# A change to a kernel

A Trainium2 kernel in raw Bass for eight cores. Each change is traced through the code before it is run; then its result is given, and at the end why.

## The inputs

From the reference program:

~~~python
kernel_name = 'mk_sandwich_d1_jaxref_1024_6b09c0'
def setup_inputs(seed: int = 0):
    np.random.seed(seed)
    _w = jnp.asarray
    def _L0_attn_setup():
        import jax, jax.numpy as jnp
        import numpy as np
        import math
        DIM_EMB = 1024
        KSQRT = math.sqrt(DIM_EMB)
        key = jax.random.key(seed)
        ks = jax.random.split(key, 7)
        b, t, e, d = (4, 4096, DIM_EMB, 1024)
        s = 1.0 / math.sqrt(e)
        return {'x': jax.random.normal(ks[0], (b, t, e), dtype=jnp.float32), 'Wq': jax.random.normal(ks[1], (d, e), dtype=jnp.float32) * s, 'bq': jax.random.normal(ks[2], (d,), dtype=jnp.float32) * s, 'Wk': jax.random.normal(ks[3], (d, e), dtype=jnp.float32) * s, 'bk': jax.random.normal(ks[4], (d,), dtype=jnp.float32) * s, 'Wv': jax.random.normal(ks[5], (d, e), dtype=jnp.float32) * s, 'bv': jax.random.normal(ks[6], (d,), dtype=jnp.float32) * s}
    _L0_attn_in = _L0_attn_setup()
    def _L0_ffn_setup():
        import jax, jax.numpy as jnp
        import numpy as np
        QB = 127.0
        EPS = 1e-05
        def _ste(x, q):
            return x + jax.lax.stop_gradient(q - x)
        def bitlinear(x, W, b):
            w_scale = jnp.clip(jnp.mean(jnp.abs(W)), EPS, None)
            Wq = _ste(W, jnp.clip(jnp.round(W / w_scale), -1.0, 1.0) * w_scale)
            x_scale = jnp.clip(jnp.max(jnp.abs(x), axis=-1, keepdims=True), EPS, None)
            xq = _ste(x, jnp.clip(jnp.round(x * (QB / x_scale)), -QB - 1.0, QB) * (x_scale / QB))
            return jnp.einsum('bnd,hd->bnh', xq, Wq) + b
        key = jax.random.key(seed)
        k0, k1, k2 = jax.random.split(key, 3)
        B, N, D = (8, 4096, 1024)
        H = int(D * 4.0)
        x = jax.random.normal(k0, (B, N, D), dtype=jnp.float32)
        W1 = jax.random.normal(k1, (H, D), dtype=jnp.float32) * 0.02
        b1 = jnp.zeros((H,), dtype=jnp.float32)
        W2 = jax.random.normal(k2, (D, H), dtype=jnp.float32) * 0.02
        b2 = jnp.zeros((D,), dtype=jnp.float32)
        return {'x': x, 'W1': W1, 'b1': b1, 'W2': W2, 'b2': b2}
    _L0_ffn_in = _L0_ffn_setup()
    _d = {
        "L0_attn_x": _L0_attn_in["x"],
        "L0_attn_Wq": _L0_attn_in["Wq"],
        "L0_attn_bq": _L0_attn_in["bq"],
        "L0_attn_Wk": _L0_attn_in["Wk"],
        "L0_attn_bk": _L0_attn_in["bk"],
        "L0_attn_Wv": _L0_attn_in["Wv"],
        "L0_attn_bv": _L0_attn_in["bv"],
        "L0_ffn_W1": _L0_ffn_in["W1"],
        "L0_ffn_b1": _L0_ffn_in["b1"],
        "L0_ffn_W2": _L0_ffn_in["W2"],
        "L0_ffn_b2": _L0_ffn_in["b2"],
    }
    _x0 = _d["L0_attn_x"]
    _d["L0_attn_x"] = jax.random.normal(jax.random.fold_in(jax.random.key(seed), 1), (1, 16384, 1024), dtype=_x0.dtype)
    del _x0
    return _d
~~~

## The kernel

This version passes the check below. Parts that the changes do not touch are left out, as marked.

~~~python
import numpy as np
from contextlib import ExitStack
import concourse.bass as bass
import concourse.mybir as mybir
from concourse.bass_utils import run_bass_kernel_spmd
F32 = mybir.dt.float32
F16 = mybir.dt.float16
BF16 = mybir.dt.bfloat16
F8 = mybir.dt.float8e4
AF = mybir.ActivationFunctionType
ALU = mybir.AluOpType
AX = mybir.AxisListType.X
P = 128
E = 1024
# ... lines 15 to 17 left out
QOWN = S_TOT // NCORES
EC = E // P
HC = H // P
NT_OWN = QOWN // P
# ... lines 22 to 27 left out
KIB = 1024
A11, A12, A21, A22, S1, S2, S4 = 0, 4, 8, 12, 16, 20, 24
# ... lines 30 to 35 stand in the diff
    if k < 0:
        return range(0)
    return range(min(64, k * 5 // 2), min(64, (k + 1) * 5 // 2))
def own(n):
    return 8 * (n // 8) + (n % 8) // 2 + 4 * (n % 2)
def build_program():
# ... lines 42 to 53 left out
    y_out = nc.dram_tensor("y_out", [QOWN, E], F32, kind="ExternalOutput").ap()
# ... lines 55 to 60 left out
    with ExitStack() as ctx:
# ... lines 62 to 77 left out
        def at(name, shape, dtype, off):
            return nc.alloc_sbuf_tensor_at(name, list(shape), dtype,
                                           offset=off).ap()
        R_K = [0, 0]
        R_K[0] = region(28 * KIB)
        R_G = region(4 * KIB)
        R_X = region(16 * KIB)
        R_K[1] = region(28 * KIB)
        R_Q = region(28 * KIB)
        R_Z = region(32 * KIB)
        R_V = region(40 * KIB)
# ... lines 89 to 92 left out
        R_N = region(2 * KIB)
# ... lines 94 to 102 left out
        vb = at("vb", [P, VRING, E], F16, R_V)
# ... lines 104 to 109 left out
              for i in range(2)]
        wst = [at(f"wst{i}", [P, E], F32, R_X + (4 + 4 * i) * KIB)
# ... lines 112 to 120 stand in the diff
        wk_f = [at(f"wk_f{i}", [P, 2, E], F32, o) for i, o in enumerate(
            (R_Q + 20 * KIB, R_K[0] + 16 * KIB, R_P, R_V + 24 * KIB))]
        wq_b = at("wq_b", [P, EC, E], BF16, R_Z)
# ... lines 124 to 131 stand in the diff
        w2 = at("w2", [P, HC, E], F8, R_K[1])
        b1 = at("b1", [P, H], F32, R_Q + 4 * KIB)
        x2 = [at(f"x2_{i}", [P, E], F32, R_Q + (20 + 4 * i) * KIB)
              for i in range(2)]
        x2 += [at(f"x2_{i + 2}", [P, E], F32, R_V + 4 * KIB * i)
               for i in range(3)]
        ob = [at("ob0", [P, E], F32, R_V + 12 * KIB),
              at("ob1", [P, E], F32, R_V + 32 * KIB)]
        zl = [at(f"zl{i}", [P, E], F16, R_V + (16 + 2 * i) * KIB)
              for i in range(2)]
        zb = [at(f"zb{i}", [P, E], F32, R_C + 4 * KIB * i) for i in range(2)]
        bv = at("bv", [P, E], F32, R_V + 20 * KIB)
        b2 = at("b2", [P, E], F32, R_V + 24 * KIB)
# ... lines 145 to 164 left out
        bqb = at("bqb", [P, EC], BF16, region(2 * EC))
# ... lines 166 to 168 left out
        fsq = cols("fsq", [16])
# ... lines 170 to 195 left out
        f_st = cols("f_st", [3, 2, 6])
        f_mv = cols("f_mv", [3, 2])
        f_ve = cols("f_ve", [3])
        f_nm = cols("f_nm", [3])
        f_rs = cols("f_rs", [3])
        f_nb = cols("f_nb", [3])
# ... lines 202 to 207 left out
        s2 = cols("s2", [4])
# ... lines 209 to 211 left out
        Z = [ps_a.enter_context(nc.psum_tensor(f"Z{i}", [P, 512], F32))
             for i in range(3)]
        tb = ps_a.enter_context(nc.psum_tensor("tb", [P, EC, P], F16))
        ps_a.close()
        ps_b = ExitStack()
        mb = [ps_b.enter_context(nc.psum_tensor(f"mb{i}", [P, 512], F32))
# ... lines 218 to 220 left out
        gb = [ps_c.enter_context(nc.psum_tensor(f"gb{i}", [P, 512], F32))
              for i in range(4)]
        ts = [ps_c.enter_context(nc.psum_tensor(f"ts{i}", [P, EC, P], F16))
# ... lines 224 to 227 left out
        dn = ps_d.enter_context(nc.psum_tensor("dn", [P, E], F32))
        up = [ps_d.enter_context(nc.psum_tensor(f"up{i}", [P, 512], F32))
              for i in range(3)]
        ps_d.close()
        def sem(name):
            return ctx.enter_context(nc.semaphore(name))
        g_self = sem("g_self")
        g_bq = sem("g_bq")
        g_id = sem("g_id")
# ... lines 237 to 239 left out
        wq_ct = sem("wq_ct")
        wk_ct = sem("wk_ct")
        m_mm = sem("m_mm")
        m_cpd = sem("m_cpd")
        m_cpa = sem("m_cpa")
# ... lines 245 to 250 stand in the diff
        g_sc = sem("g_sc")
        t0_mm = sem("t0_mm")
# ... lines 253 to 294 left out
        ws_cp = sem("ws_cp")
        ws_ok = sem("ws_ok")
# ... lines 297 to 303 stand in the diff
        b1_ld = sem("b1_ld")
        bb_ld = sem("bb_ld")
# ... lines 306 to 309 left out
        d_f = [sem(f"d_f{k}") for k in "bco"]
        g_f = [sem(f"g_f{k}") for k in "bco"]
        a_n2 = sem("a_n2")
        g_x2 = sem("g_x2")
# ... lines 314 to 320 left out
        d_cm = sem("d_cm")
        a_hq = sem("a_hq")
        dn_ck = sem("dn_ck")
# ... lines 324 to 329 stand in the diff
        def landed(n, ring):
            return 16 * (n // ring + 1)
# ... lines 332 to 336 left out
        def w_dst(w):
            if w < 32:
                c, q = w // 4, w % 4
                return w1_scr[c][:, q * E:(q + 1) * E]
            return w2_scr[w - 32]
# ... lines 342 to 371 left out
        def m_rows(e_):
            return m_lo[:, e_, :] if e_ < 4 else m_hi[:, e_ - 4, :]
        with nc.Block() as block:
            @block.gpsimd
            def _(g):
# ... lines 377 to 382 left out
                g.memset(ident[:], 0.0).then_inc(g_id, 1)
# ... lines 384 to 389 left out
                g.tensor_scalar(out=bqb[:], in0=bqc[:], scalar1=1.0,
                                scalar2=0.0, op0=ALU.mult, op1=ALU.add
                                ).then_inc(g_bq, 1)
                g.wait_ge(g_id, 1)
                g.affine_select(out=ident[:], in_=ident[:],
                                compare_op=ALU.not_equal, fill=1.0, base=0,
                                pattern=[[-1, P]], channel_multiplier=1
                                ).then_inc(g_id, 1)
                n_g = [6]
                def done(ins):
                    ins.then_inc(g_self, 1)
                    n_g[0] += 1
                    g.wait_ge(g_self, n_g[0])
# ... lines 403 to 575 left out
                def ff_columns(k, n):
                    g.wait_ge(d_f[k], n + 1)
# ... lines 578 to 587 left out
                    g.tensor_tensor(out=f_nb[:, k:k + 1],
                                    in0=f_nm[:, k:k + 1],
                                    in1=f_rs[:, k:k + 1], op=ALU.mult
                                    ).then_inc(g_f[k], 1)
                def add_x(t):
                    g.wait_ge(a_n2, t + 1)
                    g.wait_ge(xr_ld[t % 2], landed(t, 2))
                    if t >= 5:
                        g.wait_ge(y_st[t % 5], landed(t - 5, 5))
                    g.tensor_tensor(out=x2[t % 5][:], in0=zb[t % 2][:],
                                    in1=xr[t % 2][:], op=ALU.add
                                    ).then_inc(g_x2, 1)
                def add_y(t):
                    g.wait_ge(a_on, t + 1)
                    g.tensor_tensor(out=x2[t % 5][:], in0=ob[t % 2][:],
                                    in1=x2[t % 5][:], op=ALU.add
                                    ).then_inc(g_y, 1)
# ... lines 605 to 610 left out
                for t in range(NT_OWN + 2):
                    if t >= 2:
# ... lines 613 to 619 stand in the diff
                        add_x(t + 2)
            @block.sync
            def _(s):
                def load_x(p):
# ... lines 624 to 626 left out
                    elif p in (6, 7):
                        s.wait_ge(bq_mm, 1)
# ... lines 629 to 713 left out
                for u in range(NU):
# ... lines 715 to 726 left out
                    if 61 <= u < 65:
# ... lines 728 to 732 left out
                        s.dma_start(out=qa[:, pr, 0:16, :], in_=gq_scr[:, pr]
# ... lines 734 to 744 stand in the diff
                                        ).then_inc(w1_ld, 16)
# ... lines 746 to 753 left out
                for i in range(2):
                    s.dma_start(out=xr[i][:], in_=x_t[own(i)]
# ... lines 756 to 764 left out
                def load_xr(t):
                    s.wait_ge(g_x2, t - 1)
                    s.dma_start(out=xr[t % 2][:],
                                in_=x_t[own(t)]
                                ).then_inc(xr_ld[t % 2], 16)
                def store_y(t):
# ... lines 771 to 776 stand in the diff
                load_xr(2)
                store_zn(NU - 1, 0)
                store_zn(NU - 1, 1)
                for t in range(NT_OWN + 2):
                    if t + 3 < NT_OWN:
# ... lines 782 to 819 stand in the diff
                    if n >= 4 and n % 2 == 0:
                        pe.wait_ge(kc_d, n // 2 - 1)
                    elif n >= 4:
                        pe.wait_ge(kc_a, n // 2 - 1)
                    for c in range(EC):
                        mm = pe.transpose(ts[n % 4][:, c, :],
# ... lines 826 to 831 stand in the diff
                        pe.wait_ge(gt_d, n // 2 - 1)
# ... lines 833 to 837 left out
                    for e_ in range(EC):
                        mm = pe.matmul(gb[n % 4][:],
                                       m_rows(e_)[:, c * P:(c + 1) * P],
# ... lines 841 to 851 stand in the diff
                for n in range(6, 8):
                    own_keys(n)
                pe.wait_ge(d_fa, 1)
                for n in range(16):
                    query_rows(n)
                    if n >= 8:
                        own_keys(n)
                for n in range(16, 32):
                    query_rows(n)
                def product(bank, q, a, k, first, last):
                    for c in range(4):
                        mm = pe.matmul(bank[:], q[:, a + c, :], k[:, :, c, :],
# ... lines 864 to 867 left out
                def turn_tile(what, tile):
                    pe.wait_ge(a_tb, turn[what])
                    for c in range(EC):
                        mm = pe.transpose(tb[:, c, :],
                                          tile[:, c * P:(c + 1) * P],
                                          ident[:])
                    mm.then_inc(t_mm, 1)
# ... lines 875 to 925 left out
                def values(u, i, h):
# ... lines 927 to 938 left out
                    mm.then_inc(pv, 1)
# ... lines 940 to 962 left out
                def project(t):
# ... lines 964 to 974 left out
                    for h in range(2):
                        cs = slice(h * 512, h * 512 + 512)
                        for e_ in range(EC):
                            mm = pe.matmul(bank[:, cs], zt[t % 2][:, e_, :],
                                           wv[:, e_, cs], start=(e_ == 0),
                                           stop=(e_ == EC - 1))
                    mm.then_inc(pj_mm, 1)
# ... lines 982 to 984 left out
                def turn_h(t, k):
                    pe.wait_ge(a_hq, 4 * t + k + 1)
                    turn_tile(("h", t, k), hq[:, k * E:(k + 1) * E])
                def ff_up(t):
# ... lines 989 to 991 left out
                    for j in range(8):
# ... lines 993 to 997 left out
                        for e_ in range(EC):
                            mm = pe.matmul(up[n % 3][:], xqt[t % 2][:, e_, :],
                                           w1[:, e_, j * 512:(j + 1) * 512],
                                           start=(e_ == 0),
                                           stop=(e_ == EC - 1))
# ... lines 1003 to 1009 stand in the diff
                    elif k == 0:
# ... lines 1011 to 1017 stand in the diff
                                           stop=(c == HC - 1))
                    mm.then_inc(dn_ck, 1)
# ... lines 1020 to 1029 left out
                for t in range(NT_OWN + 1):
                    if t < NT_OWN:
                        ff_up(t)
                    else:
                        turn_h(t - 1, 0)
                        turn_h(t - 1, 1)
                    if 1 <= t and t + 2 < NT_OWN:
                        project(t + 2)
                    if t + 1 < NT_OWN:
                        turn_x(t + 1)
# ... lines 1040 to 1049 stand in the diff
                def done(ins):
                    ins.then_inc(d_self, 1)
                    n_v[0] += 1
                    v.wait_ge(d_self, n_v[0])
                def ln_tile(lp, i):
# ... lines 1055 to 1060 left out
                    v.bn_stats(out=bst[:, r, i, 0, :],
                               in_=xst[b][:, i, 0:512])
                    done(v.bn_stats(out=bst[:, r, i, 1, :],
                                    in_=xst[b][:, i, 512:1024]))
                    v.bn_aggr(out=mv[:, r, i, :], in_=bst[:, r, i, :, :]
                              ).then_inc(d_ln, 1)
# ... lines 1067 to 1087 stand in the diff
                                  ).then_inc(wq_ct, 1)
                def own_keys(n):
                    v.wait_ge(t0_mm, n + 1)
                    v.tensor_copy(out=kb[n // 8][:, n // 2 % 4, LO:LO + 8, :],
                                  in_=ts[n % 4][:]).then_inc(kc_d, 1)
                def query_rows(n):
# ... lines 1094 to 1099 left out
                    v.tensor_scalar(
                        out=qa[:, :, 8 * i + c, :] if n < 16 else gst[:, n % 8],
                        in0=gb[n % 4][:].rearrange("p (r t) -> p r t", r=4),
                        scalar1=gsc[:], scalar2=bqs[:, c:c + 1], op0=ALU.mult,
# ... lines 1104 to 1126 stand in the diff
                v.wait_ge(f_mm, 1)
                v.tensor_copy(out=fall[:], in_=gb[2][:, 0:2]
                              ).then_inc(d_fa, 1)
                own_keys(6)
                ln_pair(4)
                v.wait_ge(g_sc, 1)
                v.tensor_scalar(out=bqs[:], in0=bcol[:], scalar1=gsc[:],
                                scalar2=None, op0=ALU.mult).then_inc(bq_cp, 1)
# ... lines 1135 to 1143 left out
                def z_evict(u, i, h):
                    bb, pr = u // 4, u % 4
                    n = 4 * u + 2 * i + h
                    cs = slice(h * 512, h * 512 + 512)
# ... lines 1148 to 1162 left out
                    if bb % 16 == 15 and h == 1:
# ... lines 1164 to 1172 left out
                        v.tensor_scalar(
                            out=zn[bb // 16][i][:], in0=zs,
                            scalar1=linv[:, u % 4, i:i + 1], scalar2=None,
                            op0=ALU.mult).then_inc(d_zn[i], 1)
                def start_combine(u):
# ... lines 1178 to 1181 left out
                    v.tensor_tensor(out=u2[:], in0=p1s[:], in1=X[1][:],
                                    op=ALU.add).then_inc(d_u2, 1)
                    v.wait_ge(d_u2, u + 1)
                    v.wait_ge(prod_mm, prod(u, 5))
                    v.tensor_tensor(out=wb[:], in0=u2[:], in1=X[2][:],
                                    op=ALU.add).then_inc(d_w, 1)
# ... lines 1188 to 1191 left out
                    v.tensor_tensor(out=cb[1][:, hi], in0=wb[:], in1=X[3][:],
                                    op=ALU.add).then_inc(d_c22, 1)
# ... lines 1194 to 1196 left out
                    v.tensor_tensor(out=cb[0][:, hi], in0=wb[:], in1=X[1][:],
                                    op=ALU.add).then_inc(d_c12, 1)
# ... lines 1199 to 1204 left out
                    v.tensor_tensor(out=cb[1][:, 0:512], in0=u2[:],
                                    in1=X[3][:], op=ALU.add).then_inc(d_c21, 1)
# ... lines 1207 to 1272 left out
                def stats(k, src):
# ... lines 1274 to 1276 left out
                    v.bn_aggr(out=f_mv[:, k, :], in_=f_st[:, k, :, :]
                              ).then_inc(d_f[k], 1)
                def add_bv(t):
# ... lines 1280 to 1286 left out
                    v.tensor_tensor(out=zb[t % 2][:],
                                    in0=dn[:] if t == 1 else pj[:], in1=bv[:],
                                    op=ALU.add).then_inc(d_a, 1)
# ... lines 1290 to 1294 left out
                def stats_c(t):
                    v.wait_ge(g_x2, t + 1)
# ... lines 1297 to 1299 left out
                def quant_x(t):
                    c, c4 = slice(t % 2, t % 2 + 1), slice(t % 4, t % 4 + 1)
                    v.wait_ge(a_x3, t + 1)
                    done(v.reduce_max(out=xmx[:, c], in_=zb[t % 2][:],
                                       axis=AX, apply_absolute_value=True))
                    done(v.tensor_scalar_max(out=xmx[:, c], in0=xmx[:, c],
                                              scalar1=EPS))
                    v.tensor_tensor(out=s1[:, c4], in0=xmx[:, c],
                                    in1=dq[:, 0:1], op=ALU.mult)
                    done(v.reciprocal(out=xinv[:, c], in_=xmx[:, c]))
                    v.tensor_scalar(out=xinv[:, c], in0=xinv[:, c], scalar1=QB,
                                    scalar2=None, op0=ALU.mult
                                    ).then_inc(d_d, 1)
                def h_bias(t, j):
# ... lines 1314 to 1322 left out
                    v.scalar_tensor_tensor(
# ... lines 1324 to 1326 left out
                        op1=ALU.add).then_inc(d_hb, 1)
# ... lines 1328 to 1332 left out
                def quant_h(t):
# ... lines 1334 to 1341 left out
                    v.tensor_scalar(out=hinv[:, c], in0=hinv[:, c], scalar1=QB,
                                    scalar2=None, op0=ALU.mult
                                    ).then_inc(d_cm, 1)
                def out_bias(t):
                    v.wait_ge(dn_ck, 4 * t + 4)
                    if t >= 2:
                        v.wait_ge(g_y, t - 1)
                    v.wait_ge(d_cm, t + 1)
                    v.scalar_tensor_tensor(
                        out=ob[t % 2][:], in0=dn[:],
                        scalar=s2[:, t % 4:t % 4 + 1], in1=b2[:], op0=ALU.mult,
                        op1=ALU.add).then_inc(d_o, 1)
                    v.wait_ge(d_o, t + 1)
# ... lines 1355 to 1360 stand in the diff
                add_bv(1)
                stats_b(1)
                stats_c(0)
                z_evict(NU - 1, 0, 0)
                z_evict(NU - 1, 0, 1)
                quant_x(0)
# ... lines 1367 to 1379 stand in the diff
                        h_max(t, 0)
                    if t < NT_OWN:
# ... lines 1382 to 1388 stand in the diff
                        h_bias(t, 7)
                        h_max(t, 2)
                        h_max(t, 3)
                        quant_h(t)
# ... lines 1393 to 1398 stand in the diff
                    cs = slice(h * 512, h * 512 + 512)
# ... lines 1400 to 1422 stand in the diff
                    a.wait_ge(g_ln, p + 1)
                    if p >= 10:
# ... lines 1425 to 1427 left out
                    for i in range(2):
                        a.activation(out=vb[:, lo + i, :], in_=xst[b][:, i, :],
                                     func=AF.Identity,
                                     bias=lnb[:, r, i:i + 1],
                                     scale=rstd[:, r, i:i + 1]
                                     ).then_inc(a_xs, 1)
                def own_keys(n):
                    a.wait_ge(t0_mm, n + 1)
                    a.copy(out=kb[n // 8][:, n // 2 % 4, HI:HI + 8, :],
                           in_=ts[n % 4][:]).then_inc(kc_a, 1)
                def query_rows(n):
# ... lines 1439 to 1445 left out
                    a.activation(
                        out=qa[:, :, 8 * i + c, :] if n < 16 else gst[:, n % 8],
                        in_=gb[n % 4][:].rearrange("p (r t) -> p r t", r=4),
                        func=AF.Identity, scale=gsc[:], bias=bqs[:, c:c + 1]
# ... lines 1450 to 1467 stand in the diff
                    query_rows(n)
                    if n < 8:
                        normalise(4 + n // 2)
                    else:
                        own_keys(n)
# ... lines 1473 to 1480 left out
                def weight_abs(w):
                    a.wait_ge(wl_ld[w % 3], landed(w, 3))
                    a.activation(out=wst[w % 3][:], in_=wst[w % 3][:],
                                 func=AF.Abs, accum_out=asum[:, w:w + 1]
# ... lines 1485 to 1493 stand in the diff
                    a.wait_ge(t_mm, turn["p", u, i] + 1)
                    if u:
# ... lines 1496 to 1499 left out
                    a.copy(out=pt[i][:], in_=tb[:]).then_inc(a_tb, 1)
# ... lines 1501 to 1507 left out
                def turned_z(t):
# ... lines 1509 to 1514 left out
                    a.copy(out=zt[t % 2][:], in_=tb[:]).then_inc(a_tb, 1)
# ... lines 1516 to 1524 left out
                def turned_h(t, k):
                    a.wait_ge(t_mm, turn["h", t, k] + 1)
                    if t:
                        a.wait_ge(dn_ck, 4 * (t - 1) + k + 1)
# ... lines 1529 to 1531 left out
                for u in range(NU):
# ... lines 1533 to 1536 left out
                    a.copy(out=p1s[:], in_=X[0][:]).then_inc(a_p1, 1)
# ... lines 1538 to 1557 left out
                    for i in range(2):
# ... lines 1559 to 1563 left out
                        a.activation(out=pb[i][:], in_=cb[i][:], func=AF.Exp,
                                     bias=nbm[:, bb % 2, pr, i:i + 1],
                                     scale=sc[:],
                                     accum_out=rsum[:, u % 2, i:i + 1]
# ... lines 1568 to 1573 left out
                def norm_b(t):
                    a.wait_ge(g_f[0], t + 1)
                    a.activation(out=zb[t % 2][:], in_=zb[t % 2][:],
                                 func=AF.Identity, bias=f_nb[:, 0:1],
                                 scale=f_rs[:, 0:1]).then_inc(a_n2, 1)
                def norm_c(t):
                    a.wait_ge(g_f[1], t + 1)
                    a.activation(out=zb[t % 2][:], in_=x2[t % 5][:],
                                 func=AF.Identity, bias=f_nb[:, 1:2],
                                 scale=f_rs[:, 1:2]).then_inc(a_x3, 1)
                def norm_o(t):
                    a.wait_ge(g_f[2], t + 1)
# ... lines 1586 to 1591 stand in the diff
                        for i in range(2):
                            a.wait_ge(t_mm, turn["p", NU - 1, i] + 1)
                    if t >= 2:
                        a.wait_ge(t_mm, turn["x", t - 2] + 1)
                    a.activation(out=xq[t % 2][:], in_=zb[t % 2][:],
                                 func=AF.Identity, bias=c_round[:],
                                 scale=xinv[:, t % 2:t % 2 + 1]
# ... lines 1599 to 1604 left out
                def round_h(t, k):
                    if k == 0:
                        a.wait_ge(d_cm, t + 1)
                    if t:
                        a.wait_ge(t_mm, turn["h", t - 1, k] + 1)
                    a.activation(out=hq[:, k * E:(k + 1) * E],
                                 in_=hf[:, k * E:(k + 1) * E],
                                 func=AF.Identity, bias=c_round[:],
                                 scale=hinv[:, t % 2:t % 2 + 1]
# ... lines 1614 to 1619 left out
                turned_z(2)
# ... lines 1621 to 1627 stand in the diff
                            turned_h(t - 1, k)
                        if t == NT_OWN and k == 1:
                            norm_o(t - 2)
                        if t < NT_OWN:
                            gelu(t, k)
                        if k == 1 and t + 1 < NT_OWN:
                            norm_c(t + 1)
                        if k == 2 and t + 1 < NT_OWN:
                            round_x(t + 1)
                    if t + 1 < NT_OWN:
                        turned_x(t + 1)
                    if t < NT_OWN:
                        for k in range(4):
                            round_h(t, k)
                    if t + 3 < NT_OWN:
# ... lines 1643 to 1648 stand in the diff
           L0_attn_Wv, L0_attn_bv, L0_ffn_W1, L0_ffn_b1, L0_ffn_W2, L0_ffn_b2):
# ... lines 1650 to 1675 left out
~~~

## The check

Each version is built for the chip and then run in the instruction-level simulator with its race detector on. The run must end, and the outputs must be finite and agree with the reference within bounds. A version can fail by a data race, a semaphore race, a deadlock, NaN or inf, wrong values, a read of memory that it has not written, or a refusal by the build. The simulator fills memory that was never written with NaN and refuses most reads of bytes that still belong to an earlier tile.

## Change 1, to the kernel above

~~~diff
--- before.py
+++ after.py
@@ -30,6 +30,7 @@
 S3 = A21
 LO, HI, T1, T2, T3 = 0, 8, 16, 20, 24
 VRING = 20
+M_ORDER = (4, 5, 6, 7, 0, 1, 2, 3)
 FIRST_ABS, FIRST_TERN = 70, 97
 def pieces(first, u):
     k = u - first
@@ -112,9 +113,9 @@
                for i in range(3)]
         w16 = [at(f"w16{i}", [P, E], F16, o) for i, o in enumerate(
             (R_G, R_G + 2 * KIB, R_V + 38 * KIB))]
-        w8 = [at(f"w8{i}", [P, E], F8, R_V + (32 + i) * KIB) for i in range(2)]
+        w8 = [at(f"w8{i}", [P, E], F8, R_V + (32 + i) * KIB) for i in range(4)]
         zn = [[at(f"zn0{i}", [P, E], F16, R_X + 2 * KIB * i)
-               for i in range(2)],
+               for i in range(4)],
               [at("zn10", [P, E], F16, R_V + 38 * KIB),
                at("zn11", [P, E], F16, R_N)]]
         wq_f = at("wq_f", [P, EC, E], F32, R_K[1] + 16 * KIB)
@@ -124,8 +125,8 @@
         wk_b = at("wk_b", [P, EC, E], BF16, R_Z + 16 * KIB)
         m_lo = at("m_lo", [P, 4, E], BF16, R_V + 32 * KIB)
         m_hi = at("m_hi", [P, 4, E], BF16, R_C)
-        sq_d = at("sq_d", [P, 512], BF16, R_G)
-        sq_a = at("sq_a", [P, E], BF16, R_G + 2 * KIB)
+        sq_d = at("sq_d", [P, 4, 512], BF16, R_G)
+        sq_a = at("sq_a", [P, 512], BF16, R_N)
         gst = at("gst", [P, 8, 4, P], F16, R_P)
         w1 = at("w1", [P, EC, H], F8, R_K[0])
         wv = at("wv", [P, EC, E], BF16, R_X)
@@ -245,6 +246,7 @@
         bq_mm = sem("bq_mm")
         bq_cp = sem("bq_cp")
         a_sq = sem("a_sq")
+        d_sq = sem("d_sq")
         d_ft = sem("d_ft")
         f_mm = sem("f_mm")
         d_fa = sem("d_fa")
@@ -297,7 +299,7 @@
         d_rw = sem("d_rw")
         d_cl = sem("d_cl")
         a_w8 = sem("a_w8")
-        w8_st = [sem(f"w8_st{i}") for i in range(2)]
+        w8_st = [sem(f"w8_st{i}") for i in range(4)]
         wv_ld = sem("wv_ld")
         w1_ld = sem("w1_ld")
         w2_ld = sem("w2_ld")
@@ -324,6 +326,7 @@
         d_o = sem("d_o")
         a_on = sem("a_on")
         g_y = sem("g_y")
+        d_y = sem("d_y")
         y_st = [sem(f"y_st{i}") for i in range(5)]
         def prod(u, k):
             return 7 * u + (1, 6, 5, 7, 2, 3, 4).index(k) + 1
@@ -613,7 +616,7 @@
                         ff_columns(2, t - 2)
                     if t + 1 < NT_OWN:
                         ff_columns(1, t + 1)
-                    if t >= 2:
+                    if 2 <= t <= NT_OWN:
                         add_y(t - 2)
                     if t + 2 < NT_OWN:
                         ff_columns(0, t + 2)
@@ -734,11 +737,11 @@
                                     ).then_inc(q_ld[pr], 16)
                     for w in pieces(FIRST_TERN, u - 1):
                         s.wait_ge(a_w8, w + 1)
-                        s.dma_start(out=w_dst(w), in_=w8[w % 2][:]
-                                    ).then_inc(w8_st[w % 2], 16)
+                        s.dma_start(out=w_dst(w), in_=w8[w % 4][:]
+                                    ).then_inc(w8_st[w % 4], 16)
                     if u == 124:
-                        for i in range(2):
-                            s.wait_ge(w8_st[i], 16 * 32)
+                        for i in range(4):
+                            s.wait_ge(w8_st[i], 16 * 16)
                         s.wait_ge(prod_mm, prod(u - 1, 4))
                         for c in range(EC):
                             s.dma_start(out=w1[:, c, :], in_=w1_scr[c]
@@ -771,6 +774,14 @@
                     s.wait_ge(g_y, t + 1)
                     s.dma_start(out=y_out[own(t) * P:(own(t) + 1) * P, :],
                                 in_=x2[t % 5][:]).then_inc(y_st[t % 5], 16)
+                def store_last():
+                    t = NT_OWN - 1
+                    for h in range(2):
+                        cs = slice(h * 512, h * 512 + 512)
+                        s.wait_ge(d_y, h + 1)
+                        s.dma_start(
+                            out=y_out[own(t) * P:(own(t) + 1) * P, cs],
+                            in_=x2[t % 5][:, cs]).then_inc(y_st[t % 5], 16)
                 store_zn(NU - 2, 0)
                 store_zn(NU - 2, 1)
                 load_zl(3)
@@ -782,38 +793,14 @@
                         load_xr(t + 3)
                     if t + 4 < NT_OWN:
                         load_zl(t + 4)
-                    if t >= 2:
+                    if 2 <= t <= NT_OWN:
                         store_y(t - 2)
+                store_last()
                 for i in range(5):
-                    s.wait_ge(y_st[i], 16 * len(range(i, NT_OWN, 5)))
+                    n = len(range(i, NT_OWN, 5))
+                    s.wait_ge(y_st[i], 16 * (n + (i == (NT_OWN - 1) % 5)))
             @block.tensor
             def _(pe):
-                for h in range(2):
-                    cs = slice(h * 512, h * 512 + 512)
-                    for d in range(EC):
-                        if h == 0:
-                            pe.wait_ge(wq_ct, d + 1)
-                        pe.wait_ge(wk_ct, EC * h + d + 1)
-                        for e_ in range(EC):
-                            if h == 1 and d == 0 and e_ % 2 == 0:
-                                pe.wait_ge(m_cpd, e_ // 2 + 1)
-                            if h == 1 and d == 0 and e_ % 2 == 1:
-                                pe.wait_ge(m_cpa, e_ // 2 + 1)
-                            mm = pe.matmul(mb[e_][:],
-                                           wq_b[:, d, e_ * P:(e_ + 1) * P],
-                                           wk_b[:, d, cs], start=(d == 0),
-                                           stop=(d == EC - 1))
-                            if d == EC - 1:
-                                mm.then_inc(m_mm, 1)
-                pe.wait_ge(g_bq, 1)
-                pe.wait_ge(m_cpa, 6)
-                for c in range(EC):
-                    for d in range(EC):
-                        mm = pe.matmul(gb[3][:, c:c + 1],
-                                       wk_b[:, d, c * P:(c + 1) * P],
-                                       bqb[:, d:d + 1], start=(d == 0),
-                                       stop=(d == EC - 1))
-                mm.then_inc(bq_mm, 1)
                 def own_keys(n):
                     lo = 2 * (n // 2) + n % 2
                     pe.wait_ge(a_xs, n + 1)
@@ -826,6 +813,44 @@
                                           vb[:, lo, c * P:(c + 1) * P],
                                           ident[:])
                     mm.then_inc(t0_mm, 1)
+                for d in range(EC):
+                    pe.wait_ge(wq_ct, d + 1)
+                    pe.wait_ge(wk_ct, d + 1)
+                    for e_ in range(EC):
+                        mm = pe.matmul(mb[e_][:],
+                                       wq_b[:, d, e_ * P:(e_ + 1) * P],
+                                       wk_b[:, d, 0:512], start=(d == 0),
+                                       stop=(d == EC - 1))
+                        if d == EC - 1:
+                            mm.then_inc(m_mm, 1)
+                pe.wait_ge(g_id, 2)
+                for n, e_ in enumerate(M_ORDER):
+                    if e_ % 2 == 0:
+                        pe.wait_ge(m_cpd, e_ // 2 + 1)
+                    else:
+                        pe.wait_ge(m_cpa, e_ // 2 + 1)
+                    for d in range(EC):
+                        if n == 0:
+                            pe.wait_ge(wk_ct, EC + d + 1)
+                        mm = pe.matmul(mb[e_][:],
+                                       wq_b[:, d, e_ * P:(e_ + 1) * P],
+                                       wk_b[:, d, 512:1024], start=(d == 0),
+                                       stop=(d == EC - 1))
+                    mm.then_inc(m_mm, 1)
+                    if n == 6:
+                        pe.wait_ge(m_cpd, 6)
+                        pe.wait_ge(m_cpa, 6)
+                        own_keys(0)
+                        own_keys(1)
+                pe.wait_ge(g_bq, 1)
+                pe.wait_ge(m_cpa, 8)
+                for c in range(EC):
+                    for d in range(EC):
+                        mm = pe.matmul(gb[3][:, c:c + 1],
+                                       wk_b[:, d, c * P:(c + 1) * P],
+                                       bqb[:, d:d + 1], start=(d == 0),
+                                       stop=(d == EC - 1))
+                mm.then_inc(bq_mm, 1)
                 def query_rows(n):
                     b, i, c = n // 16, n // 8 % 2, n % 8
                     if n >= 4 and n % 2 == 0:
@@ -841,11 +866,9 @@
                                        kb[b][:, :, 8 * i + e_, :],
                                        start=(e_ == 0), stop=(e_ == EC - 1))
                     mm.then_inc(gt_mm, 1)
-                pe.wait_ge(g_id, 2)
+                for n in range(2, 6):
+                    own_keys(n)
                 pe.wait_ge(m_cpd, 8)
-                pe.wait_ge(m_cpa, 8)
-                for n in range(6):
-                    own_keys(n)
                 pe.wait_ge(d_ft, 1)
                 pe.matmul(gb[2][:, 0:2], ones_f[:], ftot[:], start=True,
                           stop=True).then_inc(f_mm, 1)
@@ -1003,7 +1026,7 @@
                         mm.then_inc(up_mm, 1)
                         if t and j % 2 == 1:
                             turn_h(t - 1, j // 2)
-                def ff_down(t, k):
+                def ff_down(t, k, halves=(0, 1)):
                     if t == 0 and k == 0:
                         pe.wait_ge(w2_ld, 16 * EC)
                         pe.wait_ge(d_a, 2)
@@ -1011,7 +1034,7 @@
                         pe.wait_ge(d_o, t)
                     pe.wait_ge(a_tb, turn["h", t, k] + 1)
                     for c in range(8 * k, 8 * k + 8):
-                        for h in range(2):
+                        for h in halves:
                             cs = slice(h * 512, h * 512 + 512)
                             mm = pe.matmul(dn[:, cs], hqt[:, c, :],
                                            w2[:, c, cs], start=(c == 0),
@@ -1040,10 +1063,14 @@
                     for k in range(4):
                         if k == 2 and t + 3 < NT_OWN:
                             turn_z(t + 3)
-                        if t >= 1:
+                        if 1 <= t < NT_OWN:
                             ff_down(t - 1, k)
-                        if t == NT_OWN and k < 2:
-                            turn_h(t - 1, k + 2)
+                for k in range(4):
+                    ff_down(NT_OWN - 1, k, (0,))
+                    if k < 2:
+                        turn_h(NT_OWN - 1, k + 2)
+                for k in range(4):
+                    ff_down(NT_OWN - 1, k, (1,))
             @block.vector
             def _(v):
                 n_v = [0]
@@ -1067,21 +1094,22 @@
                 def ln_pair(lp):
                     ln_tile(lp, 0)
                     ln_tile(lp, 1)
-                def m_evict(h):
+                def m_evict(h, n):
                     cs = slice(h * 512, h * 512 + 512)
-                    for e_ in range(0, EC, 2):
-                        v.wait_ge(m_mm, EC * h + e_ + 1)
-                        v.tensor_copy(out=m_rows(e_)[:, cs], in_=mb[e_][:]
-                                      ).then_inc(m_cpd, 1)
-                def m_squares(h):
+                    e_ = M_ORDER[n] if h else n
+                    v.wait_ge(m_mm, EC * h + n + 1)
+                    v.tensor_copy(out=m_rows(e_)[:, cs], in_=mb[e_][:]
+                                  ).then_inc(m_cpd, 1)
+                def m_squares(h, n):
                     cs = slice(h * 512, h * 512 + 512)
-                    for e_ in range(0, EC, 2):
-                        k = 2 * e_ + h
-                        v.wait_ge(m_cpd, 4 * h + e_ // 2 + 1)
-                        done(v.scalar_tensor_tensor(
-                            out=sq_d[:], in0=m_rows(e_)[:, cs], scalar=1.0,
-                            in1=m_rows(e_)[:, cs], op0=ALU.mult, op1=ALU.mult,
-                            accum_out=fsq[:, k:k + 1]))
+                    e_ = M_ORDER[n] if h else n
+                    k = 2 * e_ + h
+                    v.wait_ge(m_cpd, 4 * h + n // 2 + 1)
+                    v.scalar_tensor_tensor(
+                        out=sq_d[:, n // 2, :], in0=m_rows(e_)[:, cs],
+                        scalar=1.0, in1=m_rows(e_)[:, cs], op0=ALU.mult,
+                        op1=ALU.mult, accum_out=fsq[:, k:k + 1]
+                    ).then_inc(d_sq, 1)
                 def cast_q(d):
                     v.wait_ge(wq_ld[d // 2], 16)
                     v.tensor_copy(out=wq_b[:, d, :], in_=wq_f[:, d, :]
@@ -1104,23 +1132,32 @@
                         op1=ALU.add).then_inc(gt_d, 1)
                 for d in range(EC):
                     cast_q(d)
-                m_evict(0)
-                m_squares(0)
-                for p in range(3):
-                    ln_pair(p)
-                m_evict(1)
+                for n in range(0, EC, 2):
+                    m_evict(0, n)
+                for n in range(0, EC, 2):
+                    m_squares(0, n)
+                v.wait_ge(d_sq, 4)
+                m_evict(1, 0)
+                ln_pair(0)
+                m_evict(1, 2)
+                ln_pair(1)
+                m_evict(1, 4)
+                ln_pair(2)
+                own_keys(0)
+                m_evict(1, 6)
+                ln_pair(3)
+                own_keys(2)
+                for n in range(0, EC, 2):
+                    m_squares(1, n)
                 v.wait_ge(bq_mm, 1)
                 v.tensor_copy(out=bcol[:], in_=gb[3][:, 0:EC]
                               ).then_inc(bq_cp, 1)
-                own_keys(0)
-                own_keys(2)
-                ln_pair(3)
-                m_squares(1)
                 v.wait_ge(bq_cp, 1)
                 done(v.tensor_tensor(out=bsq[:], in0=bcol[:], in1=bcol[:],
                                      op=ALU.mult))
                 v.reduce_sum(out=ftot[:, 1:2], in_=bsq[:], axis=AX)
                 v.wait_ge(a_sq, 8)
+                v.wait_ge(d_sq, 8)
                 v.reduce_sum(out=ftot[:, 0:1], in_=fsq[:], axis=AX
                              ).then_inc(d_ft, 1)
                 own_keys(4)
@@ -1355,6 +1392,31 @@
                     if t:
                         v.wait_ge(a_on, t)
                     stats(2, ob[t % 2])
+                def last_out():
+                    t = NT_OWN - 1
+                    o, y = ob[t % 2], x2[t % 5]
+                    v.wait_ge(g_y, t - 1)
+                    v.wait_ge(d_cm, t + 1)
+                    v.wait_ge(a_on, t)
+                    for h in range(2):
+                        cs = slice(h * 512, h * 512 + 512)
+                        v.wait_ge(dn_ck, 4 * t + 4 + 4 * h)
+                        v.scalar_tensor_tensor(
+                            out=o[:, cs], in0=dn[:, cs],
+                            scalar=s2[:, t % 4:t % 4 + 1], in1=b2[:, cs],
+                            op0=ALU.mult, op1=ALU.add).then_inc(d_o, 1)
+                        v.wait_ge(d_o, t + 1 + h)
+                        mm = v.bn_stats(out=f_st[:, 2, h, :], in_=o[:, cs])
+                    done(mm)
+                    v.bn_aggr(out=f_mv[:, 2, :], in_=f_st[:, 2, :, :]
+                              ).then_inc(d_f[2], 1)
+                    v.wait_ge(g_x2, NT_OWN)
+                    for h in range(2):
+                        cs = slice(h * 512, h * 512 + 512)
+                        v.wait_ge(a_on, t + 1 + h)
+                        v.tensor_tensor(out=y[:, cs], in0=o[:, cs],
+                                        in1=y[:, cs], op=ALU.add
+                                        ).then_inc(d_y, 1)
                 z_evict(NU - 2, 1, 1)
                 add_bv(0)
                 stats_b(0)
@@ -1367,13 +1429,15 @@
                 z_evict(NU - 1, 1, 0)
                 z_evict(NU - 1, 1, 1)
                 for t in range(NT_OWN + 2):
-                    if t >= 2:
+                    if 2 <= t <= NT_OWN:
                         out_bias(t - 2)
                     if t < NT_OWN:
                         h_bias(t, 0)
                         h_bias(t, 1)
                     if t + 1 < NT_OWN:
                         stats_c(t + 1)
+                    if t == 0:
+                        quant_x(1)
                     if t < NT_OWN:
                         h_bias(t, 2)
                         h_bias(t, 3)
@@ -1382,7 +1446,7 @@
                         h_bias(t, 4)
                         h_bias(t, 5)
                         h_max(t, 1)
-                    if t + 1 < NT_OWN:
+                    if 1 <= t and t + 1 < NT_OWN:
                         quant_x(t + 1)
                     if t < NT_OWN:
                         h_bias(t, 6)
@@ -1393,6 +1457,7 @@
                     if t + 2 < NT_OWN:
                         add_bv(t + 2)
                         stats_b(t + 2)
+                last_out()
             @block.scalar
             def _(a):
                 def cast_k(h, d):
@@ -1400,23 +1465,22 @@
                     a.wait_ge(wk_ld[h][d // 2], 16)
                     a.copy(out=wk_b[:, d, cs], in_=wk_f[d // 2][:, d % 2, cs]
                            ).then_inc(wk_ct, 1)
-                def m_evict(h):
+                def m_evict(h, n):
                     cs = slice(h * 512, h * 512 + 512)
-                    for e_ in range(1, EC, 2):
-                        a.wait_ge(m_mm, EC * h + e_ + 1)
-                        a.copy(out=m_rows(e_)[:, cs], in_=mb[e_][:]
-                               ).then_inc(m_cpa, 1)
-                def m_squares(h):
+                    e_ = M_ORDER[n] if h else n
+                    a.wait_ge(m_mm, EC * h + n + 1)
+                    a.copy(out=m_rows(e_)[:, cs], in_=mb[e_][:]
+                           ).then_inc(m_cpa, 1)
+                def m_squares(h, n):
                     cs = slice(h * 512, h * 512 + 512)
-                    for e_ in range(1, EC, 2):
-                        k = 2 * e_ + h
-                        a.wait_ge(m_cpa, 4 * h + e_ // 2 + 1)
-                        if 4 * h + e_ // 2:
-                            a.wait_ge(a_sq, 4 * h + e_ // 2)
-                        a.activation(out=sq_a[:, 0:512], in_=m_rows(e_)[:, cs],
-                                     func=AF.Square,
-                                     accum_out=fsq[:, k:k + 1]
-                                     ).then_inc(a_sq, 1)
+                    e_ = M_ORDER[n] if h else n
+                    k = 2 * e_ + h
+                    a.wait_ge(m_cpa, 4 * h + n // 2 + 1)
+                    if 4 * h + n // 2:
+                        a.wait_ge(a_sq, 4 * h + n // 2)
+                    a.activation(out=sq_a[:], in_=m_rows(e_)[:, cs],
+                                 func=AF.Square, accum_out=fsq[:, k:k + 1]
+                                 ).then_inc(a_sq, 1)
                 def normalise(p):
                     r, lo = p % 2, 2 * p % VRING
                     b, _ = x_buf(p)
@@ -1450,18 +1514,28 @@
                     ).then_inc(gt_a, 1)
                 for d in range(EC):
                     cast_k(0, d)
-                m_evict(0)
+                for n in range(1, EC, 2):
+                    m_evict(0, n)
                 for d in range(EC):
                     cast_k(1, d)
-                m_squares(0)
+                m_squares(0, 1)
+                m_squares(0, 3)
+                m_evict(1, 1)
+                m_squares(0, 5)
+                m_squares(0, 7)
+                m_evict(1, 3)
                 normalise(0)
+                m_evict(1, 5)
                 normalise(1)
-                m_evict(1)
                 own_keys(1)
+                m_evict(1, 7)
                 own_keys(3)
                 normalise(2)
-                m_squares(1)
+                m_squares(1, 1)
+                m_squares(1, 3)
                 normalise(3)
+                m_squares(1, 5)
+                m_squares(1, 7)
                 own_keys(5)
                 own_keys(7)
                 for n in range(1, 16, 2):
@@ -1485,9 +1559,9 @@
                                  ).then_inc(a_ab, 1)
                 def weight_fp8(w):
                     a.wait_ge(d_cl, w + 1)
-                    if w >= 2:
-                        a.wait_ge(w8_st[w % 2], 16 * (w // 2))
-                    a.activation(out=w8[w % 2][:], in_=w16[w % 3][:],
+                    if w >= 4:
+                        a.wait_ge(w8_st[w % 4], 16 * (w // 4))
+                    a.activation(out=w8[w % 4][:], in_=w16[w % 3][:],
                                  func=AF.Identity, bias=c_unround[:],
                                  saturate=False).then_inc(a_w8, 1)
                 def turned_p(u, i):
@@ -1586,6 +1660,15 @@
                     a.activation(out=ob[t % 2][:], in_=ob[t % 2][:],
                                  func=AF.Identity, bias=f_nb[:, 2:3],
                                  scale=f_rs[:, 2:3]).then_inc(a_on, 1)
+                def last_norm():
+                    t = NT_OWN - 1
+                    a.wait_ge(g_f[2], t + 1)
+                    for h in range(2):
+                        cs = slice(h * 512, h * 512 + 512)
+                        a.activation(out=ob[t % 2][:, cs],
+                                     in_=ob[t % 2][:, cs], func=AF.Identity,
+                                     bias=f_nb[:, 2:3], scale=f_rs[:, 2:3]
+                                     ).then_inc(a_on, 1)
                 def round_x(t):
                     a.wait_ge(d_d, t + 1)
                     if t == 0:
@@ -1621,7 +1704,7 @@
                 round_x(0)
                 turned_x(0)
                 for t in range(NT_OWN + 2):
-                    if t >= 2 and t != NT_OWN:
+                    if 2 <= t < NT_OWN:
                         norm_o(t - 2)
                     for k in range(4):
                         if 1 <= t <= NT_OWN:
@@ -1643,6 +1726,7 @@
                         turned_z(t + 3)
                     if t + 2 < NT_OWN:
                         norm_b(t + 2)
+                last_norm()
     return nc
 _NC_CACHE = {}
 def kernel(L0_attn_x, L0_attn_Wq, L0_attn_bq, L0_attn_Wk, L0_attn_bk,
~~~

### Trace

1. Hunks, in order.
   - `M_ORDER` is added.
   - `w8` grows 2→4, and `zn[0]` 2→4.
   - `sq_d` becomes four slots, and `sq_a` moves to `R_N`.
   - Semaphores `d_sq` and `d_y` are new, and `w8_st` has four.
   - gpsimd `add_y` stops at t=16.
   - sync: ring of 4 for `w8`, `store_last`, new `y_st` totals.
   - PE: the two passes of the M product are written as separate loops, the second bank by bank in `M_ORDER`, `own_keys(0)` and `(1)` run inside the second, and the bias matmul now waits `m_cpa` 8.
   - PE tail: `ff_down` takes halves.
   - vector: per-n `m_evict`/`m_squares`, a new start order, `last_out`, `quant_x(1)` moved forward at t=0.
   - scalar: matching start order, `w8` ring, `last_norm`.

2. `w8` ring. Each tile is 1 KiB, at `R_V`+32..36 KiB. For w=4 the cast waits `w8_st[0]` ≥ 16; for w=63 it waits `w8_st[3]` ≥ 16*15. The sync side waits 16*16 on each of four, and 64/4 = 16. The new KiB 34..36 is the `vb` slot beside the one `w8[0]` and `w8[1]` already occupy; the ring lines of the second pass are left out. `ob1` shares bytes 32..36 but is written only after `w1` has landed, behind the u=124 waits. Counts agree.

3. `zn[0]` has two extra views that printed code indexes only with i in 0..1. No access follows from it.

4. Square scratch. `sq_d` is 4*512*2 = 4 KiB, exactly `R_G`. Are the slots rewritten unordered? h=0 writes slots 0..3, then `v.wait_ge(d_sq, 4)`, then h=1 writes them again. `fsq` columns 2*e_+h are distinct, and `v.wait_ge(d_sq, 8)` plus `a_sq` 8 precede the reduce. `sq_a` is 1 KiB in the 2 KiB `R_N`, serialised by `a_sq`. Any other early users of `R_N` would be on lines left out.

5. Phase two banks. n=0, e_=4 waits `m_cpd` 3, which is vector's eviction of mb[4]; n=1 waits `m_cpa` 3; n=4, e_=0 waits `m_cpd` 1; n=7, e_=3 waits `m_cpa` 2. `m_evict(1, n)` waits `m_mm` 8+n+1 and reads `mb[M_ORDER[n]]`; parity is preserved. After n=6 the PE waits `m_cpd` 6 and `m_cpa` 6, meaning e_=4,6 and 5,7 are evicted for h=1. If `ts` sits on the banks of mb[4..7] (the closing lines between the stacks are left out), `own_keys(0)` and `(1)` are clear. The bias matmul into `gb[3]` waits `m_cpa` 8, the eviction of mb[3]. `gb[2]` waits `m_cpd` 8, the eviction of mb[2].

6. Does the new start order cycle? `own_keys(0)` on the PE needs `a_xs` 1 from `normalise(0)`, which follows `m_evict(1, 3)` (`m_mm` 12, already issued) and needs `ln_pair(0)`, which follows `m_evict(1, 0)` (`m_mm` 9). Vector `m_evict(1, 2)` then supplies `m_cpd` 6. Vector `own_keys(0)` needs `t0_mm` 1, available. Scalar `own_keys(1)` needs `t0_mm` 2, then `m_evict(1, 7)` gives `m_cpa` 8, freeing the bias matmul, then `own_keys(2)`. Vector `own_keys(2)` follows. On the printed waits the chain advances.

7. PE tail. `ff_down(15, k, (0,))` produces `dn_ck` 61..64, half 1 produces 65..68. `last_out` waits 64 and 68. Half 0 is 2 KiB, one bank, so vector reads one bank while the PE fills the other. `d_o` 15 from `out_bias(14)` precedes both halves. `turn_h` order 0,1,2,3 is unchanged.

8. Last tile. `d_o` goes 15→16→17, matching `t + 1 + h`. `d_f[2]` reaches 16, gpsimd at t=17 runs `ff_columns(2, 15)`, and `last_norm` raises `a_on` to 16 and 17, which vector awaits. `x2[0]` is read by `norm_c(15)` earlier on scalar, so `a_on` 16 covers it. `g_x2` 16 covers `add_x(15)`. `y_st[0]` ends at 16*(4+1) = 80, and five stores, the last two from `store_last`, give that. This part closes.

9. `quant_x(1)` at t=0. Vector's loop now runs `h_bias(0, 0)`, `h_bias(0, 1)`, `stats_c(1)`, then `if t == 0: quant_x(1)`, and only afterwards `h_bias(0, 2)` and `h_bias(0, 3)`. The first wait inside is `v.wait_ge(a_x3, t + 1)` with t=1, so `a_x3` ≥ 2. Who gives the second increment? Only `norm_c` increments `a_x3`: `norm_c(0)` gives 1 (needed by `quant_x(0)` before the loop), and `norm_c(1)` gives 2.

10. Where does scalar issue `norm_c(1)`? In its loop at t=0: k=0 `gelu(0, 0)`; k=1 `gelu(0, 1)`, and after it `if k == 1 and t + 1 < NT_OWN: norm_c(t + 1)`. That loop is not reordered by the diff. The Trainium skill's TensorE page states that ScalarE's queue is strict FIFO, so a blocked `gelu(0, 1)` holds `norm_c(1)`.

11. Does `gelu(0, 1)` depend on `h_bias(0, 2)`? The body of `gelu` is left out. Eight `h_bias` pieces of 512 columns feed four `gelu` pieces of 1024, as `hf[:, k * E:(k + 1) * E]` in `round_h` shows, and `h_max(t, 0)` is issued after four `h_bias`. Piece k=1 therefore covers j=2 and 3, whose results are signalled by `d_hb`. A version that passes must make scalar wait for them.

12. The cycle at t=0: vector sits in `quant_x(1)` waiting for `a_x3` 2; scalar sits in `gelu(0, 1)` waiting for `h_bias(0, 3)`; that instruction lies behind `quant_x(1)` on vector. In the old order `quant_x(1)` came after `h_bias(0, 5)` and `h_max(0, 1)`, so `gelu(0, 1)` was fed first. No other engine can raise `a_x3`. The PE then stalls when the `up` banks are not drained.

13. Weighing. The start reorder, the `w8` ring and the split last tile agree in their printed counts. The stop at t=0 occurs on every schedule, before the new tail code. The remaining doubt is the left-out wait in `gelu` and any left-out early users of `R_N` and `R_G`. The forecast is a hang of vector and scalar on each other in the first feed-forward tile.

Verdict before the run: it deadlocks (chance of passing: 5 in 100).

### Result

The version deadlocked.

~~~text
DeadlockException: Deadlock detected!
simulate(): machine quiescent with 5 timeline(s) still parked — deadlock:
  Core 0: DVE waits for ACT, ACT waits for DVE.
  Core 0: DVE is stuck at I-27908 (EventSemaphore, just before kernel.py:1340): a_x3 (Sem232) is 1 and must be >= 2. ACT I-32966 (Activation, kernel.py:1655) would add 1, but comes 3 instructions after I-32963, where ACT is stuck; 14 more instructions would add to it.
  Core 0: ACT is stuck at I-32963 (EventSemaphore, just before kernel.py:1685): d_hb (Sem236) is 2 and must be >= 4. DVE I-27919 (TensorScalarPtr, kernel.py:1360) would add 1, but comes 11 instructions after I-27908, where DVE is stuck; 125 more instructions would add to it.
  Core 0: PL is stuck at I-2662 (EventSemaphore, just before kernel.py:581): d_fb (Sem224) is 2 and must be >= 3. DVE I-27960 (BNStatsAggregate, kernel.py:1314) would add 1, but comes 52 instructions after I-27908, where DVE is stuck; 13 more instructions would add to it.
  Core 0: PE is stuck at I-18258 (EventSemaphore, just before kernel.py:1022): d_hb (Sem236) is 2 and must be >= 3. DVE I-27919 (TensorScalarPtr, kernel.py:1360) would add 1, but comes 11 instructions after I-27908, where DVE is stuck; 125 more instructions would add to it.
  Core 0: SP is stuck at I-4004 (EventSemaphore, just before kernel.py:770): g_x2 (Sem231) is 2 and must be >= 3. PL I-2671 (TensorTensor, kernel.py:600) would add 1, but comes 9 instructions after I-2662, where PL is stuck; 13 more instructions would add to it.
~~~

## Trying a fix

Steps 9 to 12 found it: DVE at `a_x3` 1 of 2 is `quant_x(1)`, and ACT at `d_hb` 2 of 4 is `gelu(0, 1)`, ahead of `norm_c(1)`. The repair must issue `h_bias(0, 2)` and `h_bias(0, 3)` first; placed after `h_max(0, 0)`, `quant_x(1)` stays early.

~~~diff
--- before.py
+++ after.py
@@ -1437,10 +1437,10 @@
                     if t + 1 < NT_OWN:
                         stats_c(t + 1)
-                    if t == 0:
-                        quant_x(1)
                     if t < NT_OWN:
                         h_bias(t, 2)
                         h_bias(t, 3)
                         h_max(t, 0)
+                    if t == 0:
+                        quant_x(1)
                     if t < NT_OWN:
                         h_bias(t, 4)
~~~

Four `h_bias` calls now raise `d_hb` to 4, so ACT can pass `gelu(0, 1)` and reach `norm_c(1)`, which raises `a_x3` to 2. No count or buffer changes. The left-out wait in `h_max` likely needs only an early `gelu`. The last-tile code has not yet run, though its printed counts close, and a race in the left-out users of the moved buffers may still show. A pass is likely. Chance of passing: 85 in 100.

The patched version passed the check.

The pass confirms that `quant_x(1)` behind `h_bias(0, 3)` cures the wait cycle; the patched version was not run on a chip. "The repair must issue `h_bias(0, 2)` and `h_bias(0, 3)` first" is too strong: by the printed lines, `norm_c(1)` ahead of `gelu(0, 1)` on scalar would also break the cycle, untested. The patch gives up two `h_bias` calls and one `h_max` of the move. The forecast's word on `h_max` guessed at left-out lines.

## Why change 1 failed

The rule, from the code and the message, is that a wait must not stand, on an in-order engine, ahead of work that its own setter needs. Before the change `quant_x(1)` ran after `h_bias(0, 5)` and `h_max(0, 1)`, which protected these lines.

A chip would hang too: outside `norm_c` and `h_bias`, whose calls not yet run stand later in the same two in-order queues, no printed instruction raises either count.

The trace in hindsight. Steps 9 to 12 decided it. Step 11 rested on the left-out body of `gelu`, and the message confirms its reading. Step 12's statement that the PE stalls is confirmed as well. The doubts left in steps 4, 5 and 13, about other users of `R_N` and `R_G` and the banks under `ts`, lie in code the repair leaves alone, and the patched version raised no fault there in the simulator.

To carry over. When a call that waits is moved earlier on one in-order engine, find the instruction that supplies its count and list what stands before it on its own engine. Check that neither it nor any of those needs, directly or through another engine, work the move has left behind the wait, above all on the first trip.
